# Tail of each layer on the tensor engine: guarding the catch-up loop over node blocks and the opening of the last block

A Trainium2 kernel in raw Bass, reviewed for correctness before it was run.

## The reference

~~~python
import numpy as np
import jax
import jax.numpy as jnp
def _softmax(x, axis=-1):
    return jax.nn.softmax(x, axis=axis)
def _gelu(x):
    return jax.nn.gelu(x, approximate=True)
def _silu(x):
    return jax.nn.silu(x)
def _sigmoid(x):
    return jax.nn.sigmoid(x)
def _layernorm(x, axis=-1, eps=1e-05):
    m = jnp.mean(x, axis=axis, keepdims=True)
    v = jnp.var(x, axis=axis, keepdims=True)
    return (x - m) / jnp.sqrt(v + eps)
def _scatter_add(tgt, idx, src, axis=0):
    return tgt.at[idx].add(src)
def _segment_sum(src, seg, n):
    return jax.ops.segment_sum(src, seg, n)
kernel_name = 'mk_gnn_resnorm_d1_gnn_r8_d672a9'
def setup_inputs(seed: int=0):
    np.random.seed(seed)
    _w = jnp.asarray
    def _rec_inputs():
        import jax
        import jax.numpy as jnp
        _gk = jax.random.key(seed)
        x = -8.776e-05 + 1 * jax.random.normal(jax.random.fold_in(_gk, 1), (2500, 256), jnp.float32)
        src = jax.random.randint(jax.random.fold_in(_gk, 2), (80000,), 0, 2500, jnp.int32)
        dst = jnp.minimum((2500 * jax.random.uniform(jax.random.fold_in(_gk, 3), (80000,)) ** 2.0).astype(jnp.int32), 19999)
        _o = jnp.argsort(dst, stable=True)
        src = src[_o]
        dst = dst[_o]
        edge_type_8 = jax.random.randint(jax.random.fold_in(_gk, 12), (80000,), 0, 8, jnp.int32)
        return (x, src, dst, edge_type_8)
    x, src, dst, edge_type_8 = _rec_inputs()
    def _L0_gnn_setup():
        import jax, jax.numpy as jnp
        import numpy as np
        N_NODES = 2500
        N_EDGES = 40000
        D = 256
        R = 8
        def _xavier(key, shape):
            fan_in, fan_out = (shape[-2], shape[-1])
            bound = float(np.sqrt(6.0 / (fan_in + fan_out)))
            return jax.random.uniform(key, shape, jnp.float32, -bound, bound)
        def _rgcn_layer(x, W, self_w, b, src, dst, edge_type, num_nodes):
            xW = jnp.einsum('ni,rio->rno', x, W)
            msg = xW[edge_type, src]
            agg = jax.ops.segment_sum(msg, dst, num_segments=num_nodes)
            return agg + x @ self_w + b
        key = jax.random.key(seed)
        ks = jax.random.split(key, 10)
        x = jax.random.normal(ks[0], (N_NODES, D), jnp.float32)
        edge_index = jax.random.randint(ks[1], (2, N_EDGES), 0, N_NODES)
        edge_type = jax.random.randint(ks[2], (N_EDGES,), 0, R)
        W1 = _xavier(ks[3], (R, D, D))
        self_w1 = _xavier(ks[4], (D, D))
        b1 = jnp.zeros((D,), jnp.float32)
        W2 = _xavier(ks[5], (R, D, D))
        self_w2 = _xavier(ks[6], (D, D))
        b2 = jnp.zeros((D,), jnp.float32)
        return {'x': x, 'W1': W1, 'self_w1': self_w1, 'b1': b1, 'W2': W2, 'self_w2': self_w2, 'b2': b2, 'edge_index': edge_index, 'edge_type': edge_type}
    _L0_gnn_all = _L0_gnn_setup()
    _L0_gnn_in = {k: v for k, v in _L0_gnn_all.items() if k in ('W1', 'self_w1', 'b1', 'W2', 'self_w2', 'b2')}
    del _L0_gnn_all
    return {'x': x, 'src': src, 'dst': dst, 'edge_type_8': edge_type_8, 'L0_gnn_W1': _L0_gnn_in['W1'], 'L0_gnn_self_w1': _L0_gnn_in['self_w1'], 'L0_gnn_b1': _L0_gnn_in['b1'], 'L0_gnn_W2': _L0_gnn_in['W2'], 'L0_gnn_self_w2': _L0_gnn_in['self_w2'], 'L0_gnn_b2': _L0_gnn_in['b2']}
def reference(x, src, dst, edge_type_8, L0_gnn_W1, L0_gnn_self_w1, L0_gnn_b1, L0_gnn_W2, L0_gnn_self_w2, L0_gnn_b2):
    import jax
    import jax.numpy as jnp
    def _L0_gnn_ref(x, W1, self_w1, b1, W2, self_w2, b2, edge_index, edge_type):
        import jax, jax.numpy as jnp
        import numpy as np
        N_NODES = 2500
        N_EDGES = 40000
        D = 256
        R = 8
        def _xavier(key, shape):
            fan_in, fan_out = (shape[-2], shape[-1])
            bound = float(np.sqrt(6.0 / (fan_in + fan_out)))
            return jax.random.uniform(key, shape, jnp.float32, -bound, bound)
        def _rgcn_layer(x, W, self_w, b, src, dst, edge_type, num_nodes):
            xW = jnp.einsum('ni,rio->rno', x, W)
            msg = xW[edge_type, src]
            agg = jax.ops.segment_sum(msg, dst, num_segments=num_nodes)
            return agg + x @ self_w + b
        src, dst = (edge_index[0], edge_index[1])
        h = _rgcn_layer(x, W1, self_w1, b1, src, dst, edge_type, N_NODES)
        h = jax.nn.relu(h)
        out = _rgcn_layer(h, W2, self_w2, b2, src, dst, edge_type, N_NODES)
        return out
    edge_index = jnp.stack([src, dst])
    x = _layernorm(x + _L0_gnn_ref(x, L0_gnn_W1, L0_gnn_self_w1, L0_gnn_b1, L0_gnn_W2, L0_gnn_self_w2, L0_gnn_b2, edge_index, edge_type_8), axis=-1)
    return x
_drawn_inputs = setup_inputs
def setup_inputs(seed=0):
    import zlib
    import numpy as np
    out = dict(_drawn_inputs(seed))
    spreads = {'L0_gnn_b1': (0.0, 0.37), 'L0_gnn_b2': (0.0, 0.8)}
    factors = {}
    for name, (base, spread) in spreads.items():
        noise = np.random.default_rng([zlib.crc32(name.encode()), seed]).standard_normal(out[name].shape)
        drawn = base * np.exp(spread * noise) if base else spread * noise
        out[name] = jnp.asarray(drawn.astype(out[name].dtype))
    for name, factor in factors.items():
        out[name] = (out[name] * factor).astype(out[name].dtype)
    return out
~~~

## The kernel before

This version failed with a data race:

~~~text
PsumBankConflict: PSUM bank conflict (core 0): PE WRITE(bank5) and the earlier Activation READ(bank5) both use PSUM bank 5, partitions 0-31, and nothing orders them: the earlier instruction is Activation instruction #97 and engine PE is only synchronized with Activation instructions through #96. Two engines may not access one 2048-byte PSUM bank within the same 32-partition quadrant at the same time, reads included and whether or not their bytes overlap (here partitions 0-127 on Activation and 0-127 on PE): the bank is one single-ported RAM per partition and the hardware does not arbitrate. On trn2 the NEFF runs to completion and NRT reports TRAINIUM_NC_ERROR_TYPE_PSUM_COLLISION (NRT_EXEC_COMPLETED_WITH_ERR, code 1004), a colliding read can return corrupted data and a colliding Activation or DVE write is mostly dropped; measured for every pairing of a PE write, an Activation read or write and a DVE read or write in one block, clean across quadrants and across banks. Order the two with a semaphore wait, or put them on different banks. (neuron-cc's scheduler fences such pairs, in a pass concourse does not run; Tile serializes the accesses to each PSUM bank.)
Prior Instruction I-3115 : ACT Activation wait:S[own_turned]>=21 out=[dt.float32@own_t_set:[[250, 128], [1, 250]]] in=[dt.float32@bank5_set:[[512, 128], [1, 250]], 0, 1, 0] func=ActivationFunctionType.Copy  update:S[own_t_ready]++1
[cut]
~~~

~~~python
from contextlib import ExitStack
import concourse.bass as bass
from concourse import mybir
F32 = mybir.dt.float32
I32 = mybir.dt.int32
U32 = mybir.dt.uint32
ALU = mybir.AluOpType
ACT = mybir.ActivationFunctionType
AX = mybir.AxisListType
def gnn_resnorm(nc, x, src, dst, edge_type, w1, self_w1, b1, w2, self_w2, b2, out):
    N, D = x.shape
    E = src.shape[0]
    R = w1.shape[0]
    P = 128
    HALVES = D // P
    TILES = E // P
    SPAN = 12
    COLS = SPAN * R
    NODES = 125
    NT = N // NODES
    NC = NODES * R
    LP = 125
    LT = TILES // LP
    RING = 13
    BODY = 4 * RING
    LOOPS = TILES // BODY
    REST = TILES - LOOPS * BODY
    STAGINGS = LOOPS * BODY // RING + 2
    LISTED = STAGINGS * RING
    LOAD = 16
    OH = 4
    PIECES = 6
    EPS = 1e-5
    ACC = (N + SPAN) * R
    assert HALVES == 2 and TILES * P == E and NT * NODES == N and LP * LT == TILES
    assert REST == 1 and COLS <= P and RING // 2 == PIECES
    with ExitStack() as ctx:
        def sb(name, shape, dt):
            return ctx.enter_context(nc.sbuf_tensor(name, shape, dt))
        def ps(name, shape, dt=F32):
            return ctx.enter_context(nc.psum_tensor(name, shape, dt))
        def sem(name):
            return ctx.enter_context(nc.semaphore(name))
        sums = sb("sums", [P, HALVES, ACC], F32)
        weights = sb("weights", [P, R + 1, HALVES, D], F32)
        rows = sb("rows", [P, RING, D], F32)
        onehot = sb("onehot", [P, OH, COLS], F32)
        packed = sb("packed", [P, HALVES, R, NODES], F32)
        own = sb("own", [NODES, D], F32)
        own_t = sb("own_t", [P, HALVES, NODES], F32)
        result = sb("result", [NODES, D], F32)
        src_col = sb("src_col", [P, LISTED], mybir.dt.uint16)
        key_col = sb("key_col", [P, LISTED], mybir.dt.uint16)
        src_now = sb("src_now", [P, 2, RING], U32)
        key_now = sb("key_now", [P, 2, RING], F32)
        ident = sb("ident", [P, P], F32)
        single = sb("single", [33, TILES + 7], F32)
        offset_row = single[0:1, :].bitcast(I32)
        bias = single[32:33, 0:D]
        ones = single[32:33, D:D + P]
        zero = sb("zero", [P, 1], F32)
        scalars_row = sb("scalars_row", [1, 32], I32)
        shift = sb("shift", [P, 1], F32)
        row_sum = sb("row_sum", [NODES, NT], F32)
        neg_mean = sb("neg_mean", [NODES, NT], F32)
        square_sum = sb("square_sum", [NODES, NT], F32)
        spread = sb("spread", [NODES, NT], F32)
        eps = sb("eps", [NODES, 1], F32)
        one = sb("one", [NODES, 1], F32)
        prep = weights.rearrange("p a b c -> p (a b c)")
        L = LT * P
        dst_list, src_list, typ_list = (prep[0:LP, i * L:(i + 1) * L].bitcast(I32) for i in range(3))
        src_f, key_f = (prep[0:LP, i * L:(i + 1) * L] for i in range(3, 5))
        tile_no = prep[0:NT, 5 * L:5 * L + TILES]
        offsets_nt = prep[0:NT, 5 * L + TILES:5 * L + 2 * TILES].bitcast(I32)
        at = 5 * L + 2 * TILES
        least, most, width = (prep[0:LP, at + i * LT:at + (i + 1) * LT] for i in range(3))
        offset_f = prep[0:LP, at + 3 * LT:at + 4 * LT].bitcast(I32)
        widest = prep[0:LP, at + 4 * LT:at + 4 * LT + 1]
        limit = prep[0:NT, at + 4 * LT + 1:at + 4 * LT + 2]
        last_f = prep[0:NT, at + 4 * LT + 2:at + 4 * LT + 3]
        banks = [ps(f"bank{i}", [P, 512]) for i in range(OH + 4)]
        product = [banks[i][:, 0:HALVES * COLS].rearrange("p (h c) -> p h c", h=HALVES) for i in range(OH)]
        ps_out = banks[OH][0:NODES, 0:D]
        ps_own = banks[OH + 1][:, 0:HALVES * NODES].rearrange("p (h c) -> p h c", h=HALVES)
        ps_iota = banks[OH + 2][:, 0:COLS]
        ps_widest = banks[OH + 3][0:1, 0:LP]
        ps_last = banks[OH][0:1, 0:NT]
        hidden = nc.dram_tensor("hidden", (N, D), F32).ap()
        offset_dram = nc.dram_tensor("offset_dram", (1, TILES), I32).ap()
        s_dst = sem("s_dst")
        s_src = sem("s_src")
        s_typ = sem("s_typ")
        s_const = sem("s_const")
        s_zero = sem("s_zero")
        s_eps = sem("s_eps")
        s_iota = sem("s_iota")
        s_iota_ps = sem("s_iota_ps")
        s_ends = sem("s_ends")
        s_block = sem("s_block")
        s_stats = sem("s_stats")
        s_offset = sem("s_offset")
        s_off_st = sem("s_off_st")
        s_off_ld = sem("s_off_ld")
        s_widest = sem("s_widest")
        s_widest_t = sem("s_widest_t")
        s_width = sem("s_width")
        s_list_f = sem("s_list_f")
        s_turned = sem("s_turned")
        s_tables = sem("s_tables")
        s_limits = sem("s_limits")
        s_reach = sem("s_reach")
        s_last_f = sem("s_last_f")
        s_last_t = sem("s_last_t")
        s_last_row = sem("s_last_row")
        staged = sem("staged")
        keyed = sem("keyed")
        landed = [sem(f"landed{j}") for j in range(RING)]
        hot = sem("hot")
        multiplied = sem("multiplied")
        added = sem("added")
        weights_in = sem("weights_in")
        own_in = sem("own_in")
        residual_in = sem("residual_in")
        own_turned = sem("own_turned")
        own_t_ready = sem("own_t_ready")
        packed_ready = sem("packed_ready")
        cleared = sem("cleared")
        cleared_pool = sem("cleared_pool")
        cleared_dve = sem("cleared_dve")
        cleared_dma = sem("cleared_dma")
        transformed = sem("transformed")
        result_ready = sem("result_ready")
        hidden_out = sem("hidden_out")
        stat = sem("stat")
        x_staged = sem("x_staged")
        x_landed = sem("x_landed")
        x_hot = sem("x_hot")
        x_multiplied = sem("x_multiplied")
        x_dve = sem("x_dve")
        x_over = sem("x_over")
        s_sd = sem("s_sd")
        s_rstd_p = sem("s_rstd_p")
        s_rstd_v = sem("s_rstd_v")
        s_norm_p = sem("s_norm_p")
        s_norm_a = sem("s_norm_a")
        s_norm_v = sem("s_norm_v")
        s_out = sem("s_out")
        block = ctx.enter_context(nc.Block())
        LAST, WIDTH = 0, NT
        BY_POOL = 9
        EARLY = NT - 2
        CLEAR_BLOCK = 1700
        COPIES = 5
        CLEAR_DMA = (COPIES + 1) * CLEAR_BLOCK
        CLEAR_POOL = 15000
        M0, A0 = RING, OH
        F0 = 1
        def rows_before(layer, j):
            return layer * (LOOPS * BODY // RING + (1 if j < REST else 0)) * 16
        @block.sync
        def _(sp):
            sp.nop().then_inc(hidden_out, 16 * F0)
            sp.dma_start(src_list, src.rearrange("(p e) -> p e", p=LP)).then_inc(s_src, 16)
            sp.dma_start(dst_list, dst.rearrange("(p e) -> p e", p=LP)).then_inc(s_dst, 16)
            sp.dma_start(typ_list, edge_type.rearrange("(p e) -> p e", p=LP)).then_inc(s_typ, 16)
            sp.wait_ge(s_block, 1)
            def copy_block(i):
                at = i * CLEAR_BLOCK
                sp.dma_start(sums[:, 1, at:at + CLEAR_BLOCK], sums[:, 1, 0:CLEAR_BLOCK]).then_inc(cleared_dma, 16)
            copy_block(1)
            sp.wait_ge(s_offset, 1)
            sp.dma_start(offset_dram.rearrange("a (p t) -> (a p) t", p=LP), offset_f).then_inc(s_off_st, 16)
            copy_block(2)
            sp.wait_ge(s_off_st, 16)
            sp.dma_start(offset_row[:, 0:TILES], offset_dram).then_inc(s_off_ld, 16)
            sp.dma_start(offsets_nt, offset_dram.broadcast_to((NT, TILES))).then_inc(s_off_ld, 16)
            for i in range(3, COPIES + 1):
                copy_block(i)
            for layer, (w, sw, b, table) in enumerate(((w1, self_w1, b1, x), (w2, self_w2, b2, hidden))):
                if layer == 0:
                    sp.wait_ge(s_tables, 2 * LT)
                    sp.wait_ge(s_last_row, 1)
                else:
                    sp.wait_ge(transformed, F0 + layer * NT)
                for r in range(R):
                    sp.dma_start(weights[:, r, :, :], w[r].rearrange("(h p) o -> p h o", p=P)).then_inc(weights_in, 16)
                sp.dma_start(weights[:, R, :, :], sw.rearrange("(h p) o -> p h o", p=P)).then_inc(weights_in, 16)
                sp.dma_start(bias[:, :], b.rearrange("(a o) -> a o", a=1)).then_inc(weights_in, 16)
                if layer:
                    sp.wait_ge(hidden_out, 16 * (F0 + NT))
                def load(n):
                    sp.wait_ge(own_turned, n + (F0 + layer * NT))
                    sp.dma_start(own[:, :], table[bass.ds(n * NODES, NODES), :]).then_inc(own_in, 16)
                    if layer == 1:
                        sp.wait_ge(transformed, n + (F0 + NT))
                        sp.dma_start(result[:, :], x[bass.ds(n * NODES, NODES), :]).then_inc(residual_in, 16)
                def store(n):
                    if layer == 0:
                        sp.wait_ge(result_ready, n + (F0 + 1))
                        sp.dma_start(hidden[bass.ds(n * NODES, NODES), :], result[:, :]).then_inc(hidden_out, 16)
                load(0)
                with sp.Fori(0, NT - 1) as n:
                    load(n + 1)
                    store(n)
                store(NT - 1)
            normal = sums[:, 0, 0:N * R].rearrange("p (n c) -> p n c", n=NT)[:, :, 0:D]
            out_v = out.rearrange("(n p) d -> p n d", p=NODES)
            cut = NODES // 16 * 16
            for done, count, a, z in ((s_norm_p, BY_POOL, 0, BY_POOL), (s_norm_a, EARLY - BY_POOL, BY_POOL, EARLY),
                                      (s_norm_v, 1, EARLY, EARLY + 1), (s_norm_v, 2, EARLY + 1, NT)):
                sp.wait_ge(done, count)
                sp.dma_start(out_v[0:cut, a:z, :], normal[0:cut, a:z, :]).then_inc(s_out, 16)
                sp.dma_start(out_v[cut:NODES, a:z, :], normal[cut:NODES, a:z, :]).then_inc(s_out, 16)
            sp.wait_ge(s_out, 8 * 16)
        @block.gpsimd
        def _(pool):
            pool.memset(ident[:, :], 0.0).then_inc(s_const, 1)
            pool.wait_ge(s_const, 1)
            pool.affine_select(out=ident[:, :], in_=ident[:, :], compare_op=ALU.not_equal, fill=1.0,
                               base=0, pattern=[[-1, P]], channel_multiplier=1).then_inc(s_const, 1)
            pool.iota(onehot[:, 0, :], [[1, COLS]], base=0, channel_multiplier=0,
                      allow_small_or_imprecise_dtypes=True).then_inc(s_iota, 1)
            pool.iota(tile_no, [[1, TILES]], base=1, channel_multiplier=0,
                      allow_small_or_imprecise_dtypes=True).then_inc(s_limits, 1)
            pool.iota(limit, [[1, 1]], base=NC, channel_multiplier=NC,
                      allow_small_or_imprecise_dtypes=True).then_inc(s_limits, 1)
            pool.memset(sums[:, 1, CLEAR_DMA:CLEAR_POOL], 0.0).then_inc(cleared_pool, 1)
            def gather(table, buf, index):
                return pool.indirect_dma_start(out=rows[:, buf, :], out_offset=None, in_=table,
                                               in_offset=bass.IndirectOffsetOnAxis(ap=index, axis=0))
            pool.wait_ge(s_width, 1)
            passes = pool.value_load(scalars_row[0:1, WIDTH:WIDTH + 1], min_val=0, max_val=N) // SPAN
            need = pool.alloc_register("need")
            for layer, table in enumerate((x, hidden)):
                if layer:
                    pool.wait_ge(hidden_out, 16 * (F0 + NT))
                with pool.If(passes > 0):
                    with pool.Fori(0, passes):
                        with pool.Fori(0, TILES):
                            pool.wait_ge(x_staged, 1)
                            pool.sem_clear(x_staged)
                            gather(table, 0, src_now[:, 1, 0:1]).then_inc(x_landed, 16)
                    pool.wait_ge(x_over, layer + 1)
                with pool.Fori(0, LOOPS) as c:
                    for j in range(BODY):
                        if j % RING == 0:
                            pool.wait_ge(staged, BODY // RING * c + (layer * STAGINGS + j // RING + 1))
                        pool.reg_mov(need, BODY * c + (M0 + layer * TILES + j - RING + 1))
                        pool.wait_ge(s_width, 1)
                        pool.wait_ge(multiplied, need)
                        gather(table, j % RING, src_now[:, j // RING % 2, j % RING:j % RING + 1]).then_inc(landed[j % RING], 16)
                pool.wait_ge(staged, (layer + 1) * STAGINGS)
                pool.wait_ge(multiplied, M0 + layer * TILES + TILES - RING)
                gather(table, 0, src_now[:, 0, 0:1]).then_inc(landed[0], 16)
            pool.wait_ge(s_eps, 2)
            pool.wait_ge(s_sd, 1)
            pool.tensor_tensor(spread[:, 0:EARLY], spread[:, 0:EARLY], one[:, 0:1].broadcast_to((NODES, EARLY)),
                               ALU.pow).then_inc(s_rstd_p, 1)
            pool.wait_ge(s_rstd_p, 1)
            pool.tensor_tensor(row_sum[:, 0:EARLY], neg_mean[:, 0:EARLY], spread[:, 0:EARLY],
                               ALU.mult).then_inc(s_rstd_p, 1)
            for n in range(BY_POOL):
                y = sums[0:NODES, 0, n * NC:n * NC + D]
                pool.tensor_scalar(y, y, neg_mean[:, n:n + 1], spread[:, n:n + 1], ALU.add,
                                   ALU.mult).then_inc(s_norm_p, 1)
        @block.tensor
        def _(pe):
            pe.nop().then_inc(multiplied, M0)
            pe.nop().then_inc(transformed, F0)
            pe.nop().then_inc(own_turned, F0)
            pe.wait_ge(s_const, 2)
            for k, lst in enumerate((src_f, key_f)):
                pe.wait_ge(s_list_f, k + 1)
                for i in range(LT):
                    g = LT * k + i
                    if g >= OH:
                        pe.wait_ge(s_tables, g - OH + 1)
                    pe.transpose(banks[g % OH][:, 0:LP], lst[:, i * P:(i + 1) * P],
                                 ident[0:LP, 0:LP]).then_inc(s_turned, 1)
                    if g == OH - 1:
                        pe.wait_ge(s_widest, 1)
                        pe.transpose(ps_widest, widest, ident[0:LP, 0:LP]).then_inc(s_widest_t, 1)
            pe.wait_ge(s_last_f, 1)
            pe.transpose(ps_last, last_f, ident[0:NT, 0:NT]).then_inc(s_last_t, 1)
            pe.wait_ge(s_width, 1)
            passes = pe.value_load(scalars_row[0:1, WIDTH:WIDTH + 1], min_val=0, max_val=N) // SPAN
            pe.wait_ge(s_last_row, 1)
            CUTS = [0, 0, 4, 8, 12, 14, 16]
            node = pe.alloc_register("node")
            last = pe.alloc_register("last")
            gathered = pe.alloc_register("gathered")
            pe.reg_mov(gathered, 0)
            def begin(layer, n):
                if layer == 0:
                    pe.wait_ge(weights_in, 16 * (R + 2))
                else:
                    pe.wait_ge(weights_in, 32 * (R + 2))
                pe.wait_ge(own_in, 16 * n + 16 * (layer * NT + 1))
                for h in range(HALVES):
                    mm = pe.transpose(ps_own[:, h, :], own[:, h * P:(h + 1) * P], ident[0:NODES, 0:NODES])
                mm.then_inc(own_turned, 1)
                pe.wait_ge(result_ready, n + (F0 + layer * NT))
                pe.matmul(ps_out[:, :], ones[:, 0:NODES], bias[:, :], start=True, stop=False)
            def add_residual(n):
                pe.wait_ge(residual_in, 16 * n + 16)
                pe.matmul(ps_out[:, :], ident[0:NODES, 0:NODES], result[:, :], start=False, stop=False)
            def add_own(layer, n, last_product):
                pe.wait_ge(own_t_ready, n + (layer * NT + 1))
                for h in range(HALVES):
                    mm = pe.matmul(ps_out[:, :], own_t[:, h, :], weights[:, R, h, :], start=False,
                                   stop=last_product and h == HALVES - 1)
                return mm
            parts = [(h, r) for h in range(HALVES) for r in range(R)]
            def piece(layer, k):
                n = pe.snap(node, min_val=0, max_val=NT - 1)
                if k == 0:
                    begin(layer, n)
                    if layer:
                        add_residual(n)
                for h, r in parts[CUTS[k]:CUTS[k + 1]]:
                    if r == 0:
                        pe.wait_ge(packed_ready, 2 * n + (2 * layer * (NT - 1) + h + 1))
                    pe.matmul(ps_out[:, :], packed[:, h, r, :], weights[:, r, h, :], start=False, stop=False)
                if k == PIECES - 1:
                    add_own(layer, n, True).then_inc(transformed, 1)
            def multiply(buf, oh, hot_need, landed_need, added_need):
                pe.wait_ge(hot, hot_need)
                pe.wait_ge(landed[buf], landed_need)
                pe.wait_ge(added, added_need)
                for h in range(HALVES):
                    mm = pe.matmul(product[oh][:, h, :], rows[:, buf, h * P:(h + 1) * P], onehot[:, oh, :],
                                   start=True, stop=True)
                mm.then_inc(multiplied, 1)
            for layer in range(2):
                with pe.If(passes > 0):
                    with pe.Fori(0, passes):
                        with pe.Fori(0, TILES):
                            pe.wait_ge(x_hot, 1)
                            pe.sem_clear(x_hot)
                            pe.reg_add(gathered, gathered, 16)
                            pe.wait_ge(x_landed, pe.snap(gathered, min_val=16))
                            for h in range(HALVES):
                                mm = pe.matmul(product[0][:, h, :], rows[:, 0, h * P:(h + 1) * P],
                                               onehot[:, 0, :], start=True, stop=True)
                            mm.then_inc(x_multiplied, 1)
                pe.reg_mov(node, 0)
                pe.reg_load(last, scalars_row[0:1, LAST:LAST + 1])
                with pe.Fori(0, LOOPS) as c:
                    for j in range(BODY):
                        t0 = layer * TILES + j
                        multiply(j % RING, j % OH,
                                 BODY * c + (t0 + 1),
                                 16 * BODY // RING * c + (rows_before(layer, j % RING) + 16 * (j // RING + 1)),
                                 BODY * c + (A0 + t0 + 1 - OH))
                        if j % RING % 2 == 0 and j % RING < 2 * PIECES:
                            q, k = j // RING, (j % RING) // 2
                            done = BODY * c + RING * q
                            with pe.If(pe.snap(last, min_val=0, max_val=TILES) <= done):
                                piece(layer, k)
                                if k == PIECES - 1:
                                    pe.reg_add(node, node, 1)
                                    pe.reg_load(last, scalars_row[0:1, bass.ds(pe.snap(node, min_val=0, max_val=NT - 1), 1)])
                with pe.If(pe.snap(node, min_val=0, max_val=NT - 1) >= NT - 1):
                    begin(layer, NT - 1)
                multiply(0, (LOOPS * BODY) % OH, (layer + 1) * TILES,
                         rows_before(layer + 1, 0), A0 + (layer + 1) * TILES - OH)
                first = pe.snap(node, min_val=0, max_val=NT - 1)
                with pe.Fori(first, NT - 1) as m:
                    pe.reg_mov(node, m)
                    for k in range(PIECES):
                        piece(layer, k)
                with pe.If(pe.snap(node, min_val=0, max_val=NT - 1) < NT - 1):
                    begin(layer, NT - 1)
                add_own(layer, NT - 1, False)
                if layer:
                    add_residual(NT - 1)
                pe.wait_ge(added, A0 + (layer + 1) * TILES)
                for h, r in parts:
                    mm = pe.matmul(ps_out[:, :], sums[:, h, (NT - 1) * NC:NT * NC].rearrange("p (m r) -> p r m", r=R)[:, r, :],
                                   weights[:, r, h, :], start=False, stop=(h, r) == parts[-1])
                mm.then_inc(transformed, 1)
        @block.scalar
        def _(act):
            act.nop().then_inc(result_ready, F0)
            act.wait_ge(s_zero, 1)
            act.activation(sums[:, 0, :], zero[:, 0:1].broadcast_to((P, ACC)), ACT.Copy).then_inc(cleared, 1)
            need = act.alloc_register("need")
            def pack(layer, n):
                final = act.value_load(scalars_row[0:1, bass.ds(n, 1)], min_val=0, max_val=TILES)
                act.reg_mov(need, final + (A0 + layer * TILES))
                act.wait_ge(s_zero, 1)
                act.wait_ge(added, need)
                for h in range(HALVES):
                    act.activation(packed[:, h, :, :],
                                   sums[:, h, bass.ds(n * NC, NC)].rearrange("p (m r) -> p r m", r=R),
                                   ACT.Copy).then_inc(packed_ready, 1)
            def copy_own(layer, n):
                act.wait_ge(own_turned, n + (F0 + layer * NT + 1))
                act.activation(own_t[:, :, :], ps_own[:, :, :], ACT.Copy).then_inc(own_t_ready, 1)
            def clear(n):
                act.activation(sums[:, :, bass.ds(n * NC, NC)],
                               zero[:, None, 0:1].broadcast_to((P, HALVES, NC)), ACT.Copy).then_inc(cleared, 1)
            def finish(layer, n):
                act.reg_mov(need, n + (F0 + layer * NT + 1))
                act.wait_ge(s_zero, 1)
                act.wait_ge(transformed, need)
                if layer == 0:
                    act.wait_ge(hidden_out, 16 * n + 16 * F0)
                    act.activation(result[:, :], ps_out[:, :], ACT.Relu).then_inc(result_ready, 1)
                else:
                    act.activation(sums[0:NODES, 0, bass.ds(n * NC, D)], ps_out[:, :], ACT.Identity,
                                   accum_out=row_sum[:, bass.ds(n, 1)]).then_inc(stat, 1)
                    act.reg_mov(need, 2 * n + 1)
                    act.wait_ge(s_zero, 1)
                    act.wait_ge(stat, need)
                    act.activation(neg_mean[:, bass.ds(n, 1)], row_sum[:, bass.ds(n, 1)], ACT.Copy,
                                   scale=-1.0 / D).then_inc(stat, 1)
                    act.reg_mov(need, 2 * n + 2)
                    act.wait_ge(s_zero, 1)
                    act.wait_ge(stat, need)
                    act.activation(ps_out[:, :], ps_out[:, :], ACT.Square, bias=neg_mean[:, bass.ds(n, 1)],
                                   accum_out=square_sum[:, bass.ds(n, 1)]).then_inc(result_ready, 1)
            act.wait_ge(s_last_row, 1)
            with act.Fori(0, NT - 1) as n:
                pack(0, n)
                copy_own(0, n)
                act.reg_mov(need, 2 * n + 2)
                act.wait_ge(s_zero, 1)
                act.wait_ge(packed_ready, need)
                clear(n)
                finish(0, n)
            copy_own(0, NT - 1)
            finish(0, NT - 1)
            clear(NT - 1)
            with act.Fori(0, EARLY) as n:
                pack(1, n)
                copy_own(1, n)
                finish(1, n)
            pack(1, EARLY)
            copy_own(1, EARLY)
            def deviation(a, z):
                act.wait_ge(result_ready, F0 + NT + z)
                act.activation(spread[:, a:z], square_sum[:, a:z], ACT.Sqrt, bias=eps[:, 0:1],
                               scale=1.0 / D).then_inc(s_sd, 1)
            act.wait_ge(s_eps, 1)
            deviation(0, EARLY)
            act.wait_ge(s_rstd_p, 2)
            for n in range(BY_POOL, EARLY):
                y = sums[0:NODES, 0, n * NC:n * NC + D]
                act.activation(y, y, ACT.Identity, bias=row_sum[:, n:n + 1],
                               scale=spread[:, n:n + 1]).then_inc(s_norm_a, 1)
            finish(1, EARLY)
            copy_own(1, NT - 1)
            deviation(EARLY, NT - 1)
            finish(1, NT - 1)
            deviation(NT - 1, NT)
        @block.vector
        def _(dve):
            dve.memset(zero[:, :], 0.0).then_inc(s_zero, 1)
            dve.memset(ones[:, :], 1.0).then_inc(added, A0)
            dve.memset(src_col[:, TILES:LISTED], 0).then_inc(s_ends, 1)
            dve.memset(key_col[:, TILES:LISTED], 0).then_inc(s_ends, 1)
            dve.memset(eps[:, :], EPS).then_inc(s_eps, 1)
            dve.memset(one[:, :], -1.0).then_inc(s_eps, 1)
            dve.memset(sums[:, 1, 0:CLEAR_BLOCK], 0.0).then_inc(s_block, 1)
            dve.wait_ge(s_src, 16)
            dve.tensor_copy(src_f, src_list).then_inc(s_list_f, 1)
            dve.wait_ge(s_dst, 16)
            lists = dst_list.rearrange("p (t e) -> p t e", t=LT)
            dve.tensor_reduce(least, lists, AX.X, ALU.min).then_inc(s_stats, 1)
            dve.tensor_reduce(most, lists, AX.X, ALU.max).then_inc(s_stats, 1)
            dve.wait_ge(s_stats, 2)
            dve.tensor_tensor(width, most, least, ALU.subtract).then_inc(s_stats, 1)
            dve.tensor_scalar(offset_f, least, float(R), None, ALU.mult).then_inc(s_offset, 1)
            dve.wait_ge(s_stats, 3)
            dve.tensor_reduce(widest, width, AX.X, ALU.max).then_inc(s_widest, 1)
            def tabulate(k, table):
                cols = table[:, 0:TILES].rearrange("p (q i) -> p i q", i=LT)
                for i in range(LT):
                    g = LT * k + i
                    dve.wait_ge(s_turned, g + 1)
                    dve.tensor_copy(cols[:, i, :], banks[g % OH][:, 0:LP]).then_inc(s_tables, 1)
            def stage(table, now, buf, column):
                return dve.tensor_copy(now[:, buf, :], table[:, bass.ds(column, RING)])
            tabulate(0, src_col)
            dve.wait_ge(s_widest_t, 1)
            dve.tensor_reduce(scalars_row[0:1, WIDTH:WIDTH + 1], ps_widest, AX.X, ALU.max).then_inc(s_width, 1)
            dve.wait_ge(s_tables, LT)
            dve.wait_ge(s_ends, 2)
            stage(src_col, src_now, 0, 0).then_inc(staged, 1)
            for i in range(LT):
                e = slice(i * P, (i + 1) * P)
                op = dve.tensor_scalar(key_f[:, e], dst_list[:, e], least[:, i:i + 1], float(R), ALU.subtract, ALU.mult)
            op.then_inc(s_stats, 1)
            dve.wait_ge(s_typ, 16)
            dve.wait_ge(s_stats, 4)
            dve.tensor_tensor(key_f, key_f, typ_list, ALU.add).then_inc(s_list_f, 1)
            dve.wait_ge(s_iota, 1)
            dve.tensor_copy(ps_iota[:, :], onehot[:, 0, :]).then_inc(s_iota_ps, 1)
            tabulate(1, key_col)
            dve.memset(sums[:, 1, CLEAR_POOL:ACC], 0.0).then_inc(cleared_dve, 1)
            dve.wait_ge(s_off_ld, 32)
            dve.wait_ge(s_limits, 2)
            dve.scalar_tensor_tensor(out=tile_no, in0=offsets_nt, scalar=limit, in1=tile_no,
                                     op0=ALU.is_lt, op1=ALU.mult).then_inc(s_reach, 1)
            dve.wait_ge(s_reach, 1)
            dve.tensor_reduce(last_f, tile_no, AX.X, ALU.max).then_inc(s_last_f, 1)
            dve.wait_ge(s_last_t, 1)
            dve.tensor_copy(scalars_row[0:1, LAST:LAST + NT], ps_last).then_inc(s_last_row, 1)
            dve.wait_ge(s_tables, 2 * LT)
            dve.wait_ge(s_iota_ps, 1)
            dve.wait_ge(s_width, 1)
            passes = dve.value_load(scalars_row[0:1, WIDTH:WIDTH + 1], min_val=0, max_val=N) // SPAN
            def make_onehot(oh, key):
                return dve.tensor_scalar(onehot[:, oh, :], ps_iota[:, :], key, None, ALU.is_equal)
            def add(product_buf, offset):
                part = sums[:, :, bass.ds(offset, COLS)]
                return dve.tensor_tensor(part, part, product[product_buf][:, :, :], ALU.add)
            def wait_clear(layer):
                if layer == 0:
                    dve.wait_ge(cleared, 1)
                    dve.wait_ge(cleared_pool, 1)
                    dve.wait_ge(cleared_dma, 16 * COPIES)
                    dve.wait_ge(cleared_dve, 1)
                    dve.wait_ge(s_block, 1)
                else:
                    dve.wait_ge(cleared, 1 + NT)
            at = dve.alloc_register("at")
            offs = [dve.alloc_register(f"offset{j}") for j in range(LOAD)]
            for layer in range(2):
                T0 = layer * TILES
                if layer:
                    stage(src_col, src_now, 0, 0).then_inc(staged, 1)
                with dve.If(passes > 0):
                    wait_clear(layer)
                    dve.memset(shift[:, :], 0.0).then_inc(x_dve, 1)
                    dve.wait_ge(x_dve, 1)
                    dve.sem_clear(x_dve)
                    with dve.Fori(0, passes) as p:
                        dve.tensor_scalar(shift[:, :], shift[:, :], float(COLS), None, ALU.add).then_inc(x_dve, 1)
                        dve.wait_ge(x_dve, 1)
                        dve.sem_clear(x_dve)
                        with dve.Fori(0, TILES) as t:
                            dve.tensor_copy(src_now[:, 1, 0:1], src_col[:, bass.ds(t, 1)]).then_inc(x_staged, 1)
                            dve.tensor_copy(key_now[:, 1, 0:1], key_col[:, bass.ds(t, 1)]).then_inc(x_dve, 1)
                            dve.wait_ge(x_dve, 1)
                            dve.sem_clear(x_dve)
                            dve.tensor_scalar(onehot[:, 0, :], ps_iota[:, :], shift[:, 0:1], key_now[:, 1, 0:1],
                                              ALU.add, ALU.is_equal).then_inc(x_hot, 1)
                            base = dve.value_load(offset_row[0:1, bass.ds(t, 1)], min_val=0, max_val=N * R)
                            dve.reg_alu(at, dve.to_reg(base + (p + 1) * COLS), N * R, ALU.min)
                            dve.wait_ge(x_multiplied, 1)
                            dve.sem_clear(x_multiplied)
                            add(0, dve.snap(at, min_val=0, max_val=N * R)).then_inc(x_dve, 1)
                            dve.wait_ge(x_dve, 1)
                            dve.sem_clear(x_dve)
                    dve.nop().then_inc(x_over, 1)
                stage(key_col, key_now, 0, 0).then_inc(keyed, 1)
                stage(src_col, src_now, 1, RING).then_inc(staged, 1)
                stage(key_col, key_now, 1, RING).then_inc(keyed, 1)
                dve.wait_ge(keyed, layer * STAGINGS + 1)
                dve.wait_ge(multiplied, M0 + T0 - OH + 1)
                make_onehot(0, key_now[:, 0, 0:1]).then_inc(hot, 1)
                wait_clear(layer)
                with dve.Fori(0, LOOPS) as c:
                    for j in range(BODY):
                        g = (j + 1) // RING
                        if (j + 1) % RING == 0:
                            dve.wait_ge(keyed, BODY // RING * c + (layer * STAGINGS + g + 1))
                        dve.wait_ge(multiplied, BODY * c + (M0 + T0 + j + 2 - OH))
                        make_onehot((j + 1) % OH, key_now[:, g % 2, (j + 1) % RING:(j + 1) % RING + 1]).then_inc(hot, 1)
                        if j % LOAD == 0:
                            some = min(LOAD, BODY - j)
                            dve.reg_load(offs[:some], offset_row[0:1, bass.ds(c * BODY + j, some)])
                        dve.wait_ge(multiplied, BODY * c + (M0 + T0 + j + 1))
                        dve.wait_ge(added, BODY * c + (A0 + T0 + j))
                        add(j % OH, dve.snap(offs[j % LOAD], min_val=0, max_val=N * R)).then_inc(added, 1)
                        if j % RING == RING - 1:
                            buf = j // RING % 2
                            stage(src_col, src_now, buf, c * BODY + j + 1 + RING).then_inc(staged, 1)
                            stage(key_col, key_now, buf, c * BODY + j + 1 + RING).then_inc(keyed, 1)
                last_offset = dve.value_load(offset_row[0:1, TILES - 1:TILES], min_val=0, max_val=N * R)
                dve.wait_ge(multiplied, M0 + T0 + TILES)
                dve.wait_ge(added, A0 + T0 + TILES - 1)
                add((TILES - 1) % OH, last_offset).then_inc(added, 1)
            for g, n in enumerate(range(EARLY, NT)):
                dve.wait_ge(s_sd, g + 2)
                dve.reciprocal(spread[:, n:n + 1], spread[:, n:n + 1]).then_inc(s_rstd_v, 1)
                dve.wait_ge(s_rstd_v, g + 1)
                y = sums[0:NODES, 0, n * NC:n * NC + D]
                dve.tensor_scalar(y, y, neg_mean[:, n:n + 1], spread[:, n:n + 1], ALU.add,
                                  ALU.mult).then_inc(s_norm_v, 1)
_INS = ['x', 'src', 'dst', 'edge_type_8', 'L0_gnn_W1', 'L0_gnn_self_w1', 'L0_gnn_b1', 'L0_gnn_W2', 'L0_gnn_self_w2', 'L0_gnn_b2']
def kernel(**inputs):
    import numpy as _np
    import concourse.bacc as _bacc
    from concourse import mybir as _mybir
    from concourse.bass_utils import run_bass_kernel_spmd as _run
    nc = _bacc.Bacc("TRN2", target_bir_lowering=False, num_devices=1)
    arrays, args = {}, []
    for name in _INS:
        a = _np.ascontiguousarray(inputs[name])
        arrays[f"in_{name}_dram"] = a
        args.append(nc.dram_tensor(f"in_{name}_dram", a.shape, _mybir.dt.from_np(a.dtype), kind="ExternalInput").ap())
    args.append(nc.dram_tensor("out_dram", tuple(inputs['x'].shape), _mybir.dt.float32, kind="ExternalOutput").ap())
    gnn_resnorm(nc, *args)
    r = _run(nc, [arrays], core_ids=[0])
    return r.results[0]["out_dram"]
~~~

## The change

After the main tile loop, the tensor engine catches up on any node blocks that did not fit into the interleaved slots, then finishes the last block straight from `sums`. The change puts the catch-up `Fori` and the opening of the last block under one test of `first`. When every earlier block is already done, that code is skipped and only the `begin(layer, NT - 1)` issued before the last tile opens the block.

~~~diff
--- before.py
+++ after.py
@@ -365,13 +365,13 @@
                     begin(layer, NT - 1)
                 multiply(0, (LOOPS * BODY) % OH, (layer + 1) * TILES,
                          rows_before(layer + 1, 0), A0 + (layer + 1) * TILES - OH)
                 first = pe.snap(node, min_val=0, max_val=NT - 1)
-                with pe.Fori(first, NT - 1) as m:
-                    pe.reg_mov(node, m)
-                    for k in range(PIECES):
-                        piece(layer, k)
-                with pe.If(pe.snap(node, min_val=0, max_val=NT - 1) < NT - 1):
+                with pe.If(first < NT - 1):
+                    with pe.Fori(first, NT - 1) as m:
+                        pe.reg_mov(node, m)
+                        for k in range(PIECES):
+                            piece(layer, k)
                     begin(layer, NT - 1)
                 add_own(layer, NT - 1, False)
                 if layer:
                     add_residual(NT - 1)
~~~

## The check

The check is the build for the chip, then a run in the instruction-level simulator with its race detector on. The run must end, and the outputs must be finite and agree with the reference within bounds. The ways it can end:

A. it passes
B. a data race: two accesses to the same memory (SBUF, PSUM or DRAM) that nothing orders, a PSUM bank conflict among them
C. a semaphore race: a wait that different increments can meet, or an increment or clear that is not ordered with a wait and can change what the wait sees
D. deadlock or hang: instructions wait on each other for ever, whether the build finds the cycle, the simulator stops, or the run times out
E. NaN or inf turns up in an output or on the way
F. wrong values: finite, but they differ from the reference by more than the check allows
G. a read of memory that was never written or still holds another tile's data, or an access out of bounds
H. the build refuses the kernel: no space, an operand or instruction that the hardware rules do not allow, or a check of the builder such as low-precision accumulation
I. the chip stops the program with an error

## The review, before the run

**Cause of the old failure.** Which path runs depends on `node` after the main loop. `dst` is 2500·u², so block n closes near tile 625·√((n+1)/20). The tests fall on multiples of 13. Block 18 has `last` of about 610, and the final test is at done = 572 + 39 = 611. The margin is about 234 edges against a deviation near 44. The earlier blocks fall in distinct slots (143, 208, 247, …, 585, 598), so `node` is 19 at the end and `first` = 19.

The old code entered `Fori(first, NT - 1)` as `Fori(19, 19)`. Every other loop with a runtime bound sits under `If(passes > 0)`, which implies that a `Fori` runs once before it tests. One stray trip repeats `begin(0, 19)` and writes bank 5 while `copy_own(0, NT-1)` reads it. The counts agree: 1 + 19·5 = 96 ACT instructions precede that copy, making it #97 with wait `own_turned` >= 21. PE had seen only `finish(0, 18)`.

**The new control flow.**
- `first` = 19: the early `If(... >= NT - 1)` opens the block once and the new `If` is skipped.
- `first` < 19: the early `If` is skipped, the loop has at least one trip, and `begin` follows once.
- `first` is snapped before `node` is rewritten, so it cannot go stale.
- `node` is reset for the next layer.

**Bank 5.** `begin(0,19)` follows the `own_t_ready` >= 19 wait in `add_own(0,18)`. `begin(1,0)` follows >= 20 in `add_own(0,19)`. `begin(1,19)` follows >= 39. All are ordered.

**Bank 4.** Each `begin` waits `result_ready` >= n + 1 + 20·layer before its start matmul, so ACT's reads and its in-place Square are finished.

**Layer change.**
- Weights and bias reload after `transformed` >= 21.
- Layer 1 gathers wait `hidden_out` >= 336 = 16 + 20·16.
- `rows[0]` and `onehot[0]` are last used by tile 624, and the layer 1 numeric waits (613 and 622 multiplies) alone would be too weak. The `hidden_out` wait and DVE's wait for all 625 multiplies cover them.
- `product[0]` is covered by PE's `added` >= A0 + 625.
- DVE needs `cleared` >= 21, and ACT gives 1 + 19 + 1.

**Least trusted place: the end of layer 1, for deadlock.**
- `begin(1,19)` waits `result_ready` >= 40 before the last `multiply`, while ACT waits `s_rstd_p` >= 2 before `finish(1, EARLY)`.
- Pool supplies that after issuing its last gather. The gather needs `staged` >= 100 and 1237 multiplies, and PE has already issued 1249. Pool does not wait for the gather to land.
- ACT then runs `finish(1,18)` on `transformed` >= 40, which PE reached in slot 611. This releases `begin`.
- The transposes precede the `result_ready` wait, so `copy_own(1,19)` gets `own_turned` = 41. `add_own` gets `own_t_ready` = 40.
- SP's load 19 needs `own_turned` >= 40 and `transformed` >= 40, both met.

**Residual.** `result` is refilled only after `transformed` >= n + 21, so the previous `add_residual` has finished. Only one transfer is in flight per count on `residual_in`, `own_in` and `hidden_out`.

**`sums` in the epilogue.** Normalisation touches blocks whose adds are complete, while the last DVE windows start at column 19000. Pool, ACT and DVE take disjoint blocks. SP waits for 9, 9, 1 and 2 completions, and `s_out` totals 8·16.

**Other checks.**
- - With `passes` = 0 the highest add window ends at or below 20088, within ACC = 20096. Overflow columns receive only zeros.
- Staging reads end at column 650 = LISTED, and the tails are memset.
- `passes` is 0 at the expected tile width of about 8 nodes. The fallback is guarded anyway.
- Accumulation has one `start=True` per block and a `stop` on the last matmul.
- All arithmetic is fp32.
- The `If` and `Fori` forms are already used elsewhere in code that built.

The remaining risk is layer 1, which the failed run never reached.

A 86%, B 4%, C 2%, D 3%, E 0.5%, F 2%, G 1%, H 1%, I 0.5%.

Forecast: A

## The result

The version failed with a data race.

~~~text
RaceCondition: Single-core race (core 0)
WRITE(key_now) without proper synchronization with prior op WRITE(key_now) which is DVE instruction #1384, but this WRITE is only synchronized with DVE instructions through #1383.
Prior Instruction I-4171 : DVE TensorCopy out=[dt.float32@key_now_set+13:[[26, 128], [1, 13]]] in=[dt.uint16@key_col_set:R[DVE_tmp_4172][[650, 128], [1, 13]]]  update:S[keyed]++1
Current Instruction I-4263 : DVE TensorCopy out=[dt.float32@key_now_set+13:[[26, 128], [1, 13]]] in=[dt.uint16@key_col_set+13:[[650, 128], [1, 13]]]  update:S[keyed]++1
~~~

## The repair

A later version passed the same check. Against the failing version:

~~~diff
--- before.py
+++ after.py
@@ -531,6 +531,8 @@
             for layer in range(2):
                 T0 = layer * TILES
                 if layer:
+                    dve.wait_ge(staged, layer * STAGINGS)
+                    dve.wait_ge(keyed, layer * STAGINGS)
                     stage(src_col, src_now, 0, 0).then_inc(staged, 1)
                 with dve.If(passes > 0):
                     wait_clear(layer)
~~~

## Why

The fault is on the vector engine, at the step from layer 0 to layer 1, in lines the change does not touch. Both accesses in the message are stagings of keys into the second half of `key_now`.

**Identifying the prior write.** Here TILES = 625, BODY = 52, LOOPS = 12, RING = 13, LT = 5 and STAGINGS = 50. Counting vector datapath instructions from 1, with `passes` = 0, 36 stand before the layer loop. Three stagings and the first `make_onehot` bring the count to 40. Each trip of the main loop issues 52 one-hots, 52 adds and 8 stagings, which is 112. Twelve trips end at 40 + 1344 = 1384. So #1384 is the last line of the last trip: `stage(key_col, key_now, buf, ...)` at j = 51, with buf = 51 // 13 % 2 = 1. The match also shows that the fallback passes did not run in layer 0.

**Identifying the current write.** Its source is the fixed `key_col_set+13`, so it is `stage(key_col, key_now, 1, RING).then_inc(keyed, 1)`. In layer 0 this line stands before the main loop. Here it comes after the loop's last write, so it is layer 1's.

**The missing order.** Layer 0 gives `keyed` 2 + 48 = 50 increments. The last wait on it in that layer is at c = 11, j = 51, where g = 4: 4·11 + (0 + 4 + 1) = 49. That wait stands in front of the 50th staging. The next is `dve.wait_ge(keyed, layer * STAGINGS + 1)`, which is 51 in layer 1, but it stands after the write in question. No one waits for the 50th increment before that half is written again.

Inside the loop the double buffer is sound. By the time a half is rewritten, the staging that filled it two turns earlier has been waited for before its keys are used. The 50th staging fills columns 637 to 649, which are padding. No tile uses them, so no wait was placed for them.

**Why "through #1383".** That instruction is the last `src_now` staging, the 50th increment of `staged`.
- Pool waits for it in `pool.wait_ge(staged, (layer + 1) * STAGINGS)` and then issues the last gather.
- PE waits for that gather in `landed[0]` and multiplies.
- DVE waits for `dve.wait_ge(multiplied, M0 + T0 + TILES)`, which is 638.

This chain comes back to DVE and covers #1383. Only DVE reads `key_now`, and before layer 1 writes that half DVE waits for nothing that depends on #1384 or a later vector instruction, so #1384 has no such chain.

**The repair.** `dve.wait_ge(keyed, layer * STAGINGS)` waits for 50 before layer 1 stages anything. It orders the two writes on the semaphore that the earlier one increments, so it is a cure and not a silencing. It cannot hang, because all 50 increments come from earlier DVE instructions. The matching `staged` line adds nothing by this reasoning, since the chain above already covers #1383. The two lines were run together, so neither alone is run.

**The change under review.** The PE guard neither caused nor touched this race. The `before` run stopped on bank 5. The passing version differs from the failing one only in the two new waits, so it still holds the guard, and the bank 5 conflict is gone. That an empty `Fori` runs once is still an inference; no run shows it directly.

## On a chip

Harm on a chip is unlikely but not shown: both writes sit in one in-order vector queue with four other vector instructions between them by count (#1385 to #1388). The Trainium skill, page "VectorE: DVE Perf Modes", measures a same-engine hazard for a read straight after a write and says one intervening instruction removes it; it gives no measurement for two writes. If the earlier write did land last, padding zeros would replace the keys of tiles 13 to 25 in layer 1.

## The review in hindsight

The work on the changed lines held: the guard stayed in the version that passed. The miss lies in the layer change.

That section lists weights, gathers, `rows[0]`, `onehot[0]`, `product[0]` and `cleared`, but neither `key_now` nor `src_now`. Apart from the count `staged` >= 100 in the deadlock argument, the only line on staging is "Staging reads end at column 650 = LISTED, and the tails are memset." It checks the source columns and leaves the destination halves unexamined. The step "DVE's wait for all 625 multiplies cover them" is right for the buffers it names. It left unasked which buffer has a last write that no multiply waits for, directly or through Pool.

Two counts would have shown it: 50 increments of `keyed` in layer 0, and a highest wait of 44 + 5 = 49 before layer 1 writes the half again. Asking who waits for the 50th staging before its half is rewritten gives "nobody" for `key_now`, whereas Pool waits for the 50th `staged`.

The closing remark, "The remaining risk is layer 1, which the failed run never reached", pointed at the right region. The least trusted place was nevertheless put at a deadlock at the end of layer 1, and B was given 4%.

## What to carry to other kernels

When a double-buffered loop is run a second time, compare the increments of its semaphore with the highest value waited for before the first rewrite. A final prefetch that no one uses often has no wait. Follow same-engine write pairs on the vector engine too: the checker wants a semaphore path or an explicit drain, and a buffer read only by its own writer may get no semaphore path through other engines. After a repair moves the stopping point of a run, code beyond it counts as unchecked, including lines the change left alone.
